# A change to a kernel

A Trainium2 kernel in raw Bass. Each change is traced through the code before it is run; then its result is given, and at the end why.

## The inputs

From the reference program:

~~~python
kernel_name = 'mk_adaln_d1_jaxref_r8_f5c877'
~~~

The reference program's inputs, by name, type and shape:

~~~text
L0_attn_x: float32 [8, 256, 128]
L0_attn_Wq: float32 [16, 128, 64]
L0_attn_Wk: float32 [16, 128, 64]
L0_attn_Wv: float32 [16, 128, 64]
L0_attn_Wp: float32 [1024, 128]
L0_attn_bp: float32 [128]
L0_attn_rel_table: float32 [33, 16]
L0_ffn_Wr: float32 [128, 8]
L0_ffn_br: float32 [8]
L0_ffn_W1: float32 [8, 128, 512]
L0_ffn_b1: float32 [8, 512]
L0_ffn_W2: float32 [8, 512, 128]
L0_ffn_b2: float32 [8, 128]
L0_ffn_gamma: float32 [128]
L0_ffn_beta: float32 [128]
L0_ffn_token_mask: int32 [4, 256]
L0_c: float32 [8, 128]
L0_wmod: float32 [128, 768]
~~~

## The kernel

This version passes the check below. Parts that the changes do not touch are left out, as marked.

~~~python
import concourse.bass as bass
from concourse import mybir
from contextlib import ExitStack
def adaln_attention_moe_kernel(nc, x, Wq, Wk, Wv, Wp, bp, rel_table, Wr, br, W1, b1, W2, b2,
                               gamma, beta, c, wmod, out):
    f32 = mybir.dt.float32
    f32r = mybir.dt.float32r
    bf16 = mybir.dt.bfloat16
    i32 = mybir.dt.int32
    ALU = mybir.AluOpType
    ACT = mybir.ActivationFunctionType
    X = mybir.AxisListType.X
    B, T, C = x.shape
    H, _, D = Wq.shape
    E, _, F = W1.shape
    P = 128
    REL = 16
    NT = B * T // P
    TPB = T // P
    assert (T, C, D, H, TPB) == (256, P, 64, 16, 2)
    CAP = -(-B * T * 5 // (4 * E))
    SLOTS = E * CAP
    TRASH = SLOTS
    NOWHERE = 2 * B * T
    SLOT_TILES = SLOTS // P
    PAIR = 2 * CAP // P
    HALF = CAP % P
    assert 2 * CAP == PAIR * P and 2 * HALF == P
    HG = 4
    NHG = H // HG
    GROUPS = B * NHG
    UNROLL = 2 * NHG
    FT = F // P
    EPS = 1e-5
    NEG = -1e30
    SCALE = float(D) ** -0.5
    BAND = P + T - 1
    BITS = 30
    DIGIT = 3
    ROUNDS = BITS // DIGIT
    CANDS = 2 ** DIGIT - 1
    ROUND_UNROLL = 5
    MODS = 6
    OUT_CHUNKS = 4
    SA, CA, GA, SB, CB, GB = range(MODS)
    ctx = ExitStack()
    with ctx:
        def sb(name, shape, dt=f32, within=ctx):
            return within.enter_context(nc.sbuf_tensor(name, shape, dt))
        def sem(name):
            return ctx.enter_context(nc.semaphore(name))
        mod_dram = nc.dram_tensor("mod_dram", [B, MODS * C], f32, kind="Internal").ap()
        band_dram = nc.dram_tensor("band_dram", [H, BAND], f32, kind="Internal").ap()
        h2_dram = nc.dram_tensor("h2_dram", [B * T, C], f32, kind="Internal").ap()
        ye_dram = nc.dram_tensor("ye_dram", [B * T * 2, C], f32, kind="Internal").ap()
# ... lines 56 to 70 left out
        NEWTON = 3
# ... lines 72 to 88 left out
        ngt_bf = sb("ngt_bf", [P, E], bf16)
        slot_i = sb("slot_i", [P, 3, 2, NT], i32)
        slot_f = sb("slot_f", [P, 2, 2, NT])
        lane_iota = sb("lane_iota", [P, P])
        tile_iota = sb("tile_iota", [P, SLOT_TILES])
        digit = sb("digit", [P, 2, 2, NT])
        held = sb("held", [P, 2, SLOT_TILES])
        token_of = sb("token_of", [P, 2, SLOT_TILES], i32)
        row_of = sb("row_of", [P, SLOT_TILES], i32)
        HI, LO = 0, 1
        attn = ExitStack()
        A_r = sb("A_r", [P, 2, H, C], f32r, attn)
        G_r = sb("G_r", [P, 2, H, C], f32r, attn)
        bias_sb = sb("bias_sb", [P, H, T], f32, attn)
        S2 = sb("S2", [P, 2, HG, P + T], f32, attn)
        rowmin = sb("rowmin", [P, 2, 2 * HG], f32, attn)
        rowsum = sb("rowsum", [P, 2, 2 * HG], f32, attn)
        rowinv = sb("rowinv", [P, 2, 2 * HG], f32, attn)
        oT = sb("oT", [P, T], f32, attn)
        h2_cur = sb("h2_cur", [P, TPB, C], f32, attn)
        h2T = sb("h2T", [P, T], f32, attn)
        stats2 = sb("stats2", [P, TPB, 6], f32, attn)
        mv2 = sb("mv2", [P, TPB, 2], f32, attn)
        nw2 = sb("nw2", [P, 4, TPB], f32, attn)
        gtmp = sb("gtmp", [P, 2, TPB, C], f32, attn)
        h_cur = sb("h_cur", [P, TPB, C], f32, attn)
        hTk = sb("hTk", [P, 2, 2, T], f32r, attn)
        start = ExitStack()
        wqk = sb("wqk", [P, 2, H, D], f32, start)
        wqT = sb("wqT", [P, H // 2, C], f32, start)
        wkT = sb("wkT", [P, H // 2, C], f32, start)
        wmod_sb = sb("wmod_sb", [P, MODS * C], f32, start)
        modrow = sb("modrow", [B, MODS, C], f32, start)
        gsign = sb("gsign", [B, 2, C], f32, start)
        band = sb("band", [H, BAND], f32, start)
        wv = sb("wv", [P, H, D], f32, start)
        wvT = sb("wvT", [P, H // 2, C], f32, start)
        wp_sb = sb("wp_sb", [P, H // 2, C], f32, start)
        start.close()
        h_r = sb("h_r", [P, 2, 2, TPB, C], f32r, attn)
        hTq = sb("hTq", [P, 2, 2, T], f32r, attn)
        kT = sb("kT", [P, 2, 2, HG, T], f32r, attn)
        uT = sb("uT", [P, 2, 2, HG, T], f32r, attn)
        pT0 = sb("pT0", [P, 2, 2, HG, T], f32r, attn)
        pT1 = sb("pT1", [P, 2, 2, HG, P], f32r, attn)
        tabT = sb("tabT", [H, 2 * REL + 1], f32, attn)
        cT = sb("cT", [P, B], f32, attn)
        silu = sb("silu", [P, 3, B], f32, attn)
        attn.close()
        w1_sb = sb("w1_sb", [P, E, F])
        w2_sb = sb("w2_sb", [P, E, FT, C])
        y_got = sb("y_got", [P, NT, 2, C])
        lane_is = sb("lane_is", [P, 2, NT, P], bf16)
        tile_is = sb("tile_is", [P, 2, NT, SLOT_TILES])
        tile_val = sb("tile_val", [P, 2, NT, 2, SLOT_TILES], bf16)
# ... lines 144 to 150 left out
        banks = ctx.enter_context(nc.psum_tensor("banks", [P, 8, 512], f32))
        KU, SP_, TP, OB, AUX, HT0 = (0, 1), (2, 3), (4, 5), 6, 7, 2
        ld_x0 = sem("ld_x0")
        ld_x, ld_w, ld_wp, ld_c, ld_mod, ld_tab, ld_small, ld_bias, st_band = (
            sem(n) for n in ("ld_x", "ld_w", "ld_wp", "ld_c", "ld_mod", "ld_tab", "ld_small",
                             "ld_bias", "st_band"))
        ld_w1, ld_w2 = sem("ld_w1"), sem("ld_w2")
        zero_set, zero_st = sem("zero_set"), sem("zero_st")
        id_set, id_made, band_made = sem("id_set"), sem("id_made"), sem("band_made")
        const_made = sem("const_made")
        silu_exp, silu_made = sem("silu_exp"), sem("silu_made")
        mod_ready, modrow_made, st_mod, ld_mod0, ld_modr = (
            sem(n) for n in ("mod_ready", "modrow_made", "st_mod", "ld_mod0", "ld_modr"))
        wt_ready, wt_high = sem("wt_ready"), sem("wt_high")
        wT_copied, wt_low = sem("wT_copied"), sem("wt_low")
        stats_made, hn_chain = sem("stats_made"), sem("hn_chain")
        hr_high, hr_low, hTk_high, hTq_made = sem("hr_high"), sem("hr_low"), sem("hTk_high"), sem("hTq_made")
        k_high, t_high, u_high = sem("k_high"), sem("t_high"), sem("u_high")
        hn_made = sem("hn_made")
        hcur_made, hT_ready, hT_copied = sem("hcur_made"), sem("hT_ready"), sem("hT_copied")
        k_ready, k_copied = sem("k_ready"), sem("k_copied")
        s_ready, biased, expd, normed = sem("s_ready"), sem("biased"), sem("expd"), sem("normed")
        t_ready, t_copied = sem("t_ready"), sem("t_copied")
        u_ready, u_copied = sem("u_ready"), sem("u_copied")
        o_ready, oT_copied = sem("o_ready"), sem("oT_copied")
        oN_ready, h2_made = sem("oN_ready"), sem("h2_made")
        h2T_ready, h2T_copied = sem("h2T_ready"), sem("h2T_copied")
        lg_ready, lg_copied = sem("lg_ready"), sem("lg_copied")
        inv_made = sem("inv_made")
        dve_chain = sem("dve_chain")
# ... lines 181 to 201 left out
        def both(ap):
            return ap.unsqueeze(1).to_broadcast([P, TPB, C])
        LAG_S, LAG_T, LAG_U, LAG_O = 2, 3, 4, 5
        TRANSPOSES, G_IN_STEP = (0, 1, 2, 3, 8, 9), ((), (8, 9), (10, 11, 12), (13,))
        CONSTS = 9 + CANDS
        W_BANK = (4, 5, 6, 7, 4, 5, 6, 7, 4, 5, 6, 4, 5, 6)
        STEPS = GROUPS + 2 * NHG + 1
        def each_slot_tile(ap):
            return ap.unsqueeze(3).to_broadcast([P, 2, NT, SLOT_TILES])
        def to_output(eng, tensor_tensor, s, scaled, made):
            n = NT // OUT_CHUNKS
            tiles, bs = slice(n * s, n * (s + 1)), slice(n * s // TPB, n * (s + 1) // TPB)
            part = hn[:, tiles, :].rearrange("p (b t) n -> p b t n", t=TPB)
            eng.wait_ge(fin_norm, n * (s + 1))
            tensor_tensor(part, part, ggb[:, bs, :].unsqueeze(2).to_broadcast([P, n // TPB, TPB, C]),
                          op=ALU.mult).then_inc(scaled, 1)
            eng.wait_ge(scaled, s % (OUT_CHUNKS - 1) + 1)
            tensor_tensor(out_sb[:, tiles, :], hn[:, tiles, :], xgb[:, tiles, :], op=ALU.add).then_inc(made, 1)
        def y_tiles(e):
            whole, mid = PAIR // 2, PAIR // 2
            if e % 2 == 0:
                return [(t, 0, P) for t in range(whole)] + [(mid, 0, HALF)]
            return [(mid, HALF, P)] + [(t, 0, P) for t in range(mid + 1, PAIR)]
        def flip(ap):
            return ap.rearrange("p (t n) -> p t n", n=P)[:, :, ::-1]
        def heads_of(q):
            k = (q - 4) if q < 8 else (q - 10)
            return slice(k % 2 + 8 * (k // 2), k % 2 + 8 * (k // 2) + 7, 2)
        class Links:
            def __init__(self, eng, chain, base=0, alone=False):
                self.eng, self.chain, self.count, self.alone = eng, chain, base, alone
            def __call__(self, ins):
                self.count = self.count + 1
                ins.then_inc(self.chain, 1)
                self.eng.wait_ge(self.chain, reached(self.eng, self.count) if self.alone else self.count)
        wait_register = {}
        def reached(eng, value):
            if not isinstance(value, int):
                if eng not in wait_register:
                    wait_register[eng] = eng.alloc_register("reached")
                eng.reg_mov(wait_register[eng], value)
                value = wait_register[eng]
            eng.wait_ge(id_made, 1)
            return value
        def pT_part(r, a, k):
            part = pT1[:, r, a, :, :] if k == 2 else pT0[:, r, a, 2 * k:2 * k + 2, :]
            return part.rearrange("p h t -> p (h t)")
        def w_at(at):
            return at // NHG
        def has(at, lag):
            return 0 <= at - lag < GROUPS
        def attention(eng, step):
            for m in range(UNROLL):
                step(m, m, m // NHG)
            with eng.Fori(1, GROUPS // UNROLL) as i:
                for j in range(UNROLL):
                    step(UNROLL * i + j, UNROLL + j, 2 * i + j // NHG)
            for m in range(GROUPS, STEPS):
                step(m, m, m // NHG)
        @block.sync
        def _(sp):
# ... lines 263 to 278 left out
            sp.dma_start(wv[:, :, :], Wv.rearrange("h c d -> c h d")).then_inc(ld_wp, 16)
            sp.dma_start(wp_sb[:, :, :], Wp.rearrange("(g p) n -> p g n", p=P)).then_inc(ld_wp, 16)
            sp.dma_start(mod[:, 2:, :, :].rearrange("p b a n -> p b (a n)"), mod_dram[2:, :].partition_broadcast(P)
                         ).then_inc(ld_modr, 16)
            for dst, src in ((gamma_bc, gamma), (beta_bc, beta), (br_bc, br)):
                sp.dma_start(dst[:, :], src.partition_broadcast(P)).then_inc(ld_small, 16)
            sp.dma_start(b2_bc[:, :, :], b2.partition_broadcast(P)).then_inc(ld_small, 16)
            sp.dma_start(wr_sb[:, :], Wr).then_inc(ld_small, 16)
# ... lines 287 to 301 left out
            for s in range(OUT_CHUNKS):
                sp.wait_ge(*((out_made, s + 1) if s < OUT_CHUNKS - 1 else (last_made, 1)))
                sp.dma_start(out.rearrange("b (t p) n -> p (b t) n", p=P)[:, n * s:n * (s + 1), :],
                             out_sb[:, n * s:n * (s + 1), :]).then_inc(st_out, 16)
            sp.wait_ge(st_out, 16 * OUT_CHUNKS)
        @block.gpsimd
        def _(pool):
# ... lines 309 to 336 left out
            def input_of(b):
                links = Links(pool, hn_chain, 4 * (b - 1))
                hb, xb = hn[:, 2 * b:2 * b + TPB, :], xr[:, 2 * b:2 * b + TPB, :]
                def each(ap):
                    return ap[:, 2 * b:2 * b + TPB].unsqueeze(2).to_broadcast([P, TPB, C])
                links(t_(hb, xb, each(mv[:, :, 0]), op=ALU.subtract))
                links(t_(hb, hb, each(rstd[:, :]), op=ALU.mult))
                links(t_(hb, hb, both(mod[:, b, CA, :]), op=ALU.mult))
                links(t_(hb, hb, both(mod[:, b, SA, :]), op=ALU.add))
            def step(m, at, w):
                if at == 0:
                    pool.wait_ge(stats_made, 1)
                    pool.wait_ge(ld_mod0, 16)
                if at == 1:
                    pool.wait_ge(ld_modr, 16)
                b = w - 2
                late = w_at(at) >= 2
                links = Links(pool, ln2_pool, LN2_POOL_LINKS * b, alone=True)
                def mods(k):
                    return mod[:, bass.ds(b, 1), k, :].to_broadcast([P, TPB, C])
                if at % NHG == 2 and late:
                    xb = xr[:, bass.ds(2 * b, TPB), :]
                    pool.wait_ge(attn_made, reached(pool, b + 1))
                    links(t_(gtmp[:, 1, :, :], gtmp[:, 0, :, :], mods(GA), op=ALU.mult))
                    t_(xb, xb, gtmp[:, 1, :, :], op=ALU.add).then_inc(x2_made, 1)
                if has(at, LAG_S):
                    n, r = m - LAG_S, at % 2
                    for k, (lo, hi) in enumerate(((0, P), (P, P + T))):
                        pool.wait_ge(inv_made, reached(pool, 2 * n + k + 1))
                        part = S2[:, r, :, lo:hi]
                        t_(part, part, rowinv[:, r, HG * k:HG * k + HG].unsqueeze(2)
                           .to_broadcast([P, HG, hi - lo]), op=ALU.mult).then_inc(normed, 1)
                if at % NHG == 0 and has(at, 0):
                    pool.wait_ge(hT_copied, reached(pool, w + 1))
                    if w_at(at) >= 2:
                        pool.wait_ge(s_ready, reached(pool, 3 * (m - 5) + 3))
                    for k in (HI, LO):
                        nc.gpsimd.tensor_copy(hTq[:, w_at(at) % 2, k, :].rearrange("p (t n) -> p t n", n=P),
                                              flip(hTk[:, w_at(at) % 2, k, :].bitcast(f32))).then_inc(hTq_made, 1)
                if at < B - 1:
                    input_of(at + 1)
                if at == B - 1:
                    nc.gpsimd.memset(hn[:, NT:, :], 0.0).then_inc(hn_chain, 4)
                if at % NHG == 3 and late:
                    links.count = LN2_POOL_LINKS * b + 1
                    pool.wait_ge(h2T_ready, reached(pool, w - 1))
                    pool.wait_ge(norm2_made, reached(pool, b + 1))
                    links(t_(gtmp[:, 1, :, :], gtmp[:, 0, :, :], mods(CB), op=ALU.mult))
                    t_(h2_cur[:, :, :], gtmp[:, 1, :, :], mods(SB), op=ALU.add).then_inc(h2_made, 1)
                    pool.wait_ge(h2_made, reached(pool, b + 2))
                    nc.gpsimd.tensor_copy(hn[:, bass.ds(2 * b, TPB), :], h2_cur[:, :, :]).then_inc(h2_kept, 1)
            attention(pool, step)
            pool.wait_ge(ld_small, 16 * 6)
            def per_batch(ap):
                return ap.unsqueeze(1).to_broadcast([P, B, C])
# ... lines 392 to 423 left out
        def _(act):
            act.dma_start(xr[:, 0:TPB, :], x[0].rearrange("(t p) n -> p t n", p=P)).then_inc(ld_x0, 16)
            act.dma_start(tabT[:, :], rel_table.rearrange("r h -> h r"), allow_slow_non_contiguous=True).then_inc(ld_tab, 16)
            act.dma_start(bp_bc[:, :], bp.partition_broadcast(P)).then_inc(ld_tab, 16)
            act.wait_ge(ld_c, 16)
            nc.scalar.activation(silu[:, 0, :], cT[:, :], ACT.Exp, scale=-1.0).then_inc(silu_exp, 1)
            def weights_out(q):
                act.wait_ge(wt_ready, q + 1)
                src = banks[:, W_BANK[q], :]
                if q in TRANSPOSES:
                    dst = {0: wqT, 1: wkT, 4: wvT}[q // 2][:, 4 * (q % 2):4 * (q % 2) + 4, :]
                    nc.scalar.activation(dst.rearrange("p g n -> p (g n)"), src, ACT.Copy).then_inc(wT_copied, 1)
                else:
                    dst = (A_r if q < 8 else G_r)[:, HI, heads_of(q), :]
                    nc.scalar.activation(dst, src.rearrange("p (g n) -> p g n", g=4), ACT.Copy,
                                         scale=SCALE if q < 8 else 1.0).then_inc(wt_high, 1)
            for q in range(8):
                weights_out(q)
            def step(m, at, w):
                def exps(ks):
                    if not has(at, LAG_S):
                        return
                    n, r = m - LAG_S, at % 2
                    for k in ks:
                        h = k % HG
                        part = S2[:, r, h, P:P + T] if k // HG else S2[:, r, h, 0:P]
                        act.wait_ge(biased, 2 * HG * n + k + 1)
                        nc.scalar.activation(part, part, ACT.Exp, scale=-1.0,
                                             bias=rowmin[:, r, k:k + 1],
                                             accum_out=rowsum[:, r, k:k + 1]).then_inc(expd, 1)
                def t_part(k):
                    if not has(at, LAG_T):
                        return
                    n, r = m - LAG_T, (at - LAG_T) % 2
                    act.wait_ge(t_ready, 3 * n + k + 1)
                    if at - LAG_T >= 2:
                        act.wait_ge(u_ready, 2 * (m - 5) + 2)
                    nc.scalar.activation(pT_part(r, HI, k), banks[:, TP[(3 * (at - LAG_T) + k) % 2], :],
                                         ACT.Copy).then_inc(t_high, 1)
                def u_part(k):
                    if not has(at, LAG_U):
                        return
                    n = m - LAG_U
                    act.wait_ge(u_ready, 2 * n + k + 1)
                    if at - LAG_U >= 2:
                        act.wait_ge(o_ready, m - 5)
                    nc.scalar.activation(uT[:, at % 2, HI, 2 * k:2 * k + 2, :].rearrange("p h t -> p (h t)"),
                                         banks[:, KU[k], :], ACT.Copy).then_inc(u_high, 1)
                exps((0, 1, 2, 3))
                u_part(0)
                exps((4, 5))
                t_part(0)
                u_part(1)
                exps((6, 7))
                t_part(1)
                t_part(2)
                if has(at, 0):
                    for k in range(2):
                        act.wait_ge(k_ready, 2 * m + k + 1)
                        if at >= 2:
                            act.wait_ge(s_ready, 3 * (m - 2) + 3)
                        nc.scalar.activation(
                            kT[:, at % 2, HI, 2 * k:2 * k + 2, :].rearrange("p h t -> p (h t)"),
                            banks[:, KU[k], :], ACT.Copy).then_inc(k_high, 1)
                if at < len(G_IN_STEP):
                    for q in G_IN_STEP[at]:
                        weights_out(q)
                if at % NHG == 0 and 2 <= w_at(at) < B + 2:
                    act.wait_ge(o_ready, m - 4)
                    nc.scalar.activation(oT[:, :].rearrange("p (t n) -> p t n", n=P),
                                         flip(banks[:, OB, 0:T]), ACT.Copy).then_inc(oT_copied, 1)
            attention(act, step)
            act.wait_ge(top_made, 1)
# ... lines 497 to 506 left out
            for t in range(NT):
                if t % n == 0:
                    act.wait_ge(ld_y[t // n], 16)
                nc.scalar.activation(y_got[:, t, 1, :], y_got[:, t, 1, :], ACT.Identity,
                                     scale=rv[:, G2, t:t + 1]).then_inc(fin_gated, 1)
            for t in range(NT):
                if t % n == 0:
                    act.wait_ge(fin_stats, t // n + 1)
                nc.scalar.activation(hn[:, t, :], hn[:, t, :], ACT.Identity, scale=rstd[:, t:t + 1],
                                     bias=rv[:, SPARE, t:t + 1]).then_inc(fin_norm, 1)
        @block.tensor
        def _(pe):
            mm, tr = nc.tensor.matmul, nc.tensor.transpose
            pe.wait_ge(const_made, CONSTS)
            pe.wait_ge(id_made, 1)
            def weights(q):
                if q in TRANSPOSES:
                    pe.wait_ge(ld_w if q < 4 else ld_wp, 32)
                    if q >= 8:
                        pe.wait_ge(wt_low, 2)
                    w_ = wqk[:, q // 2, :, :] if q < 4 else wv[:, :, :]
                elif q < 8:
                    pe.wait_ge(wT_copied, 4)
                else:
                    pe.wait_ge(wT_copied, 6)
                    pe.wait_ge(wt_low, 5 if q == 13 else 4)
                for g in range(4):
                    out_ = banks[:, W_BANK[q], g * P:(g + 1) * P]
                    if q in TRANSPOSES:
                        gg = 4 * (q % 2) + g
                        last = tr(out_, w_[:, 2 * gg:2 * gg + 2, :].rearrange("p h d -> p (h d)"), ident[:, :])
                        continue
                    h = range(H)[heads_of(q)][g]
                    lo = D * (h % 2)
                    l, r = (wkT, wqT) if q < 8 else (wvT, wp_sb)
                    last = mm(out_, l[lo:lo + D, h // 2, :], r[lo:lo + D, h // 2, :], start=True, stop=True)
                last.then_inc(wt_ready, 1)
            pe.wait_ge(silu_made, 1)
            pe.wait_ge(ld_mod, 16)
            for k, (lo, hi) in enumerate(((0, 512), (512, MODS * C))):
                mm(banks[0:B, k, 0:hi - lo], silu[:, 1, :], wmod_sb[:, lo:hi],
                   start=True, stop=True).then_inc(mod_ready, 1)
            for q in range(8):
# ... lines 550 to 553 left out
            last.then_inc(hT_ready, 1)
            def mm3(out_, l, r, start, stop):
                mm(out_, l(HI), r(HI), start=start, stop=False)
                mm(out_, l(HI), r(LO), start=False, stop=False)
                return mm(out_, l(LO), r(HI), start=False, stop=stop)
            def step(m, at, w):
                def scores(k):
                    if not has(at, LAG_S):
                        return
                    n, r, par = m - LAG_S, at % 2, (at - LAG_S) // NHG % 2
# ... lines 564 to 567 left out
                    if at - LAG_S > 0 or k == 2:
                        pe.wait_ge(biased, 8 * n + (-2, 0, 4)[k])
                    tile = 0 if k == 0 else 1
                    mm3(banks[:, SP_[(3 * at + k) % 2], :],
                        lambda a: hTq[:, par, a, tile * P:(tile + 1) * P],
                        lambda a: kT[:, r, a, :, 0:P] if k == 0 else kT[:, r, a, 2 * k - 2:2 * k, :],
                        True, True).then_inc(s_ready, 1)
                def transposed(k):
                    if not has(at, LAG_T):
                        return
                    n, r = m - LAG_T, (at - LAG_T) % 2
                    if k == 0:
                        pe.wait_ge(normed, 2 * n + 2)
                    if at == LAG_T and k < 2:
                        pe.wait_ge(wt_low, 6 + k)
                    if at - LAG_T > 0 or k == 2:
                        pe.wait_ge(t_copied, 3 * n + k - 1)
                    for q in range(4):
                        if k < 2:
                            h, t = 2 * k + q // 2, q % 2
                            src = S2[:, r, h, 0:P] if t == 0 else S2[:, r, h, P:2 * P]
                        else:
                            src = S2[:, r, q, 2 * P:3 * P]
                        last = tr(banks[:, TP[(3 * (at - LAG_T) + k) % 2], q * P:(q + 1) * P], src, ident[:, :])
                    last.then_inc(t_ready, 1)
                def weighted(k):
                    if not has(at, LAG_U):
                        return
                    n, r, par = m - LAG_U, at % 2, (at - LAG_U) // NHG % 2
                    if k == 0:
                        if (at - LAG_U) % NHG == 0:
                            pe.wait_ge(hr_low, w)
                        pe.wait_ge(t_copied, 3 * n + 3)
                    if has(at, 1):
                        pe.wait_ge(k_copied, 2 * (m - 1) + k + 1)
                    else:
                        pe.wait_ge(u_copied, 2 * (m - 5) + k + 1)
                    mm3(banks[:, KU[k], :], lambda a: h_r[:, par, a, 0, :],
                        lambda a: pT0[:, r, a, 2 * k:2 * k + 2, :], True, False)
                    mm3(banks[:, KU[k], :].rearrange("p (h t) -> p h t", h=2)[:, :, P:T],
                        lambda a: h_r[:, par, a, 1, :],
                        lambda a: pT1[:, r, a, 2 * k:2 * k + 2, :], False, True).then_inc(u_ready, 1)
                if at == 2 * NHG - 1:
                    pe.wait_ge(ld_small, 16 * 6)
# ... lines 612 to 617 left out
                transposed(1)
                if at % NHG == 0 and w_at(at) >= 2:
                    pe.wait_ge(h2_made, w - 1)
                    if w_at(at) < B:
                        pe.wait_ge(hT_copied, w + 1)
                    for t in range(TPB):
                        last = tr(banks[:, AUX, t * P:(t + 1) * P], h2_cur[:, t, :], ident[:, :])
                    last.then_inc(h2T_ready, 1)
                if at % NHG == 1 and w_at(at) >= 2:
                    pe.wait_ge(oT_copied, w - 1)
                    pe.wait_ge(lg_copied, w - 1)
                    for t in range(TPB):
                        last = tr(banks[:, AUX, T + t * P:T + (t + 1) * P], oT[:, t * P:(t + 1) * P],
                                  ident[:, :])
                    last.then_inc(oN_ready, 1)
                if has(at, LAG_O):
                    n, r, g = m - LAG_O, (at - LAG_O) % 2, (at - LAG_O) % NHG
                    if at == LAG_O:
                        pe.wait_ge(wt_low, 8)
                    pe.wait_ge(u_copied, 2 * n + 2)
                    if g == 0 and w_at(at) >= 2:
                        pe.wait_ge(oT_copied, w - 1)
                    for j in range(HG):
                        last = mm3(banks[:, OB, 0:T], lambda a: G_r[:, a, HG * g + j, :],
                                   lambda a: uT[:, r, a, j, :], g == 0 and j == 0, g == NHG - 1 and j == HG - 1)
                    last.then_inc(o_ready, 1)
                transposed(2)
                if at % NHG == 2 and w_at(at) < B:
                    pe.wait_ge(hcur_made, w + 2)
                    pe.wait_ge(hT_copied, w + 1)
                    if w_at(at) >= 2:
                        pe.wait_ge(attn_made, w - 1)
                    for t in range(TPB):
                        last = tr(banks[:, AUX, t * P:(t + 1) * P], h_cur[:, t, :], ident[:, :])
                    last.then_inc(hT_ready, 1)
                if has(at, 0):
                    if at % NHG == 0:
                        pe.wait_ge(hT_copied, w + 1)
                    if at == 0:
                        pe.wait_ge(wt_low, 4)
                    for k in range(2):
                        if has(at, LAG_U):
                            pe.wait_ge(u_copied, 2 * (m - LAG_U) + k + 1)
                        elif at >= 1:
                            pe.wait_ge(k_copied, 2 * (m - 1) + k + 1)
                        for j in range(2):
                            last = mm3(banks[:, KU[k], j * T:(j + 1) * T],
                                       lambda a: A_r[:, a, HG * (at % NHG) + 2 * k + j, :],
                                       lambda a: hTk[:, w_at(at) % 2, a, :], True, True)
                        last.then_inc(k_ready, 1)
                if at < len(G_IN_STEP):
                    for q in G_IN_STEP[at]:
                        weights(q)
                if at % NHG == 0 and w_at(at) >= 2:
                    pe.wait_ge(h2T_copied, w - 1)
                    for t in range(TPB):
                        last = mm(banks[:, AUX, T + t * E:T + (t + 1) * E], h2T[:, t * P:(t + 1) * P],
                                  wr_sb[:, :], start=True, stop=True)
                    last.then_inc(lg_ready, 1)
# ... lines 677 to 686 left out
            def prefix(bank, mask):
                out_ = banks[:, bank, 0:NT * E].rearrange("p (t e) -> p t e", e=E)
                last = mm(out_, before_bf[:, :], mask, start=True, stop=False)
                for t in range(NT - 1):
                    last = mm(out_[:, t + 1:, :], ones_bf[:, :],
                              mask[:, t:t + 1, :].to_broadcast([P, NT - 1 - t, E]),
                              start=False, stop=t == NT - 2)
                return last
# ... lines 695 to 709 left out
            def expert_in(q):
                pe.wait_ge(ld_xe[q], 16 * PAIR)
                for k in range(2):
                    if q >= 1:
                        pe.wait_ge(x_copied, 2 * (q - 1) + k + 1)
                    for t in range(4 * k, min(4 * k + 4, PAIR)):
                        last = tr(banks[:, k, (t % 4) * P:(t % 4 + 1) * P], xe_sb[:, q, t, :], ident[:, :])
                    last.then_inc(x_ready, 1)
            def first(e):
                pe.wait_ge(x_copied, 2 * (e // 2) + 2)
                pe.wait_ge(ld_w1, 16)
                for f in range(FT):
                    if e >= 1:
                        pe.wait_ge(gelu_done, FT * (e - 1) + f + 1)
                    mm(banks[:, 2 + f, 0:CAP], w1_sb[:, e, f * P:(f + 1) * P],
                       xeT[:, e // 2, CAP * (e % 2):CAP * (e % 2 + 1)],
                       start=True, stop=True).then_inc(f_ready, 1)
            def second(e):
                pe.wait_ge(gelu_done, FT * (e + 1))
                pe.wait_ge(ld_w2, 16)
                if e >= 2:
                    pe.wait_ge(y_copied, 2 * (e - 2) + 2)
                for k, (tile, first_row, end_row) in enumerate(y_tiles(e)):
                    lo = tile * P + first_row - CAP * (e % 2)
                    for f in range(FT):
                        last = mm(banks[first_row:end_row, 6 + e % 2, k * C:(k + 1) * C],
                                  gT[:, e % 2, f, lo:lo + end_row - first_row], w2_sb[:, e, f, :],
                                  start=f == 0, stop=f == FT - 1)
                last.then_inc(y_ready, 1)
# ... lines 739 to 746 left out
        def _(dve):
            v = nc.vector
            link = Links(dve, dve_chain)
            def rsqrt_ops(out_, z, a, var, variance):
                stt, ts = v.scalar_tensor_tensor, v.tensor_scalar
                yield lambda: ts(var, variance, EPS, None, op0=ALU.add)
                yield lambda: ts(a.bitcast(i32), var.bitcast(i32), 1, None, op0=ALU.logical_shift_right)
                yield lambda: ts(z.bitcast(i32), a.bitcast(i32), -1.0, float(0x5f3759df),
                                 op0=ALU.mult, op1=ALU.add)
                for k in range(NEWTON):
                    yield lambda k=k: stt(a, z, 0.25 ** k, z, op0=ALU.mult, op1=ALU.mult)
                    yield lambda: v.tensor_tensor(a, a, var, op=ALU.mult)
                    yield lambda: stt(z, a, -3.0, z, op0=ALU.add, op1=ALU.mult)
                yield lambda: ts(out_, z, (-0.5) ** NEWTON, None, op0=ALU.mult)
            def rsqrt(linked, out_, var, n):
                for op in rsqrt_ops(out_, nwt[:, 1, 0:n], nwt[:, 2, 0:n], nwt[:, 0, 0:n], var):
                    linked(op())
# ... lines 764 to 783 left out
            def statistics(lo, hi, out_):
                for t in range(lo, hi):
                    last = v.bn_stats(stats[:, t, :], xr[:, t, :])
                link(last)
                for t in range(lo, hi):
                    last = v.bn_aggr(mv[:, t, :], stats[:, t, :])
                link(last)
                rsqrt(link, out_, mv[:, lo:hi, 1], hi - lo)
            dve.wait_ge(ld_x0, 16)
            dve.wait_ge(ld_x, 16)
            statistics(0, NT, rstd_all[:, :])
            v.tensor_copy(rstd[:, :], rstd_all[:, :]).then_inc(stats_made, 1)
            def weight_low(q):
                dve.wait_ge(wt_high, q - 3 if q < 8 else q - 5)
                half = A_r if q < 8 else G_r
                v.scalar_tensor_tensor(half[:, LO, heads_of(q), :],
                                       banks[:, W_BANK[q], :].rearrange("p (g n) -> p g n", g=4),
                                       SCALE if q < 8 else 1.0, half[:, HI, heads_of(q), :].bitcast(f32),
                                       op0=ALU.mult, op1=ALU.subtract).then_inc(wt_low, 1)
            dve.wait_ge(ld_mod0, 16)
            for t in range(TPB):
                last = v.tensor_scalar(hn[:, t, :], xr[:, t, :], mv[:, t, 0:1], rstd_all[:, t:t + 1],
                                       op0=ALU.subtract, op1=ALU.mult)
            link(last)
            link(v.tensor_tensor(hn[:, 0:TPB, :], hn[:, 0:TPB, :], both(mod[:, 0, CA, :]), op=ALU.mult))
            v.tensor_tensor(h_cur[:, :, :], hn[:, 0:TPB, :], both(mod[:, 0, SA, :]), op=ALU.add
                            ).then_inc(hcur_made, 1)
            for q in range(4, 8):
                weight_low(q)
            dve.wait_ge(hT_ready, 1)
            v.tensor_copy(hTk[:, 0, HI, :], banks[:, HT0, 0:T]).then_inc(hTk_high, 1)
            dve.wait_ge(hTk_high, 1)
            v.tensor_tensor(hTk[:, 0, LO, :], banks[:, HT0, 0:T], hTk[:, 0, HI, :].bitcast(f32),
                            op=ALU.subtract).then_inc(hT_copied, 1)
            def ln2_ops(b):
                yield lambda: [v.bn_stats(stats2[:, t, :], xr[:, bass.ds(2 * b + t, 1), :]) for t in range(TPB)][-1]
                yield lambda: [v.bn_aggr(mv2[:, t, :], stats2[:, t, :]) for t in range(TPB)][-1]
                yield from rsqrt_ops(nw2[:, 1, :], nw2[:, 1, :], nw2[:, 2, :], nw2[:, 3, :], mv2[:, :, 1])
                yield lambda: [v.tensor_scalar(gtmp[:, 0, t, :], xr[:, bass.ds(2 * b + t, 1), :],
                                               mv2[:, t, 0:1], nw2[:, 1, t:t + 1],
                                               op0=ALU.subtract, op1=ALU.mult) for t in range(TPB)][-1]
            LN2_OPS = 7 + 3 * NEWTON
            ln2_left = {}
            def ln2(at, w, count=1):
                if at % NHG < 2 or w_at(at) < 2:
                    return
                b, key = w - 2, at // NHG
                if key not in ln2_left:
                    ln2_left[key] = list(ln2_ops(b))
                for _ in range(count):
                    done = LN2_OPS - len(ln2_left[key])
                    if done == LN2_OPS:
                        return
                    if done == 0:
                        dve.wait_ge(x2_made, reached(dve, b + 1))
                    else:
                        dve.wait_ge(ln2_dve, reached(dve, (LN2_OPS - 1) * b + done))
                    last = ln2_left[key].pop(0)()
                    last.then_inc(norm2_made if done == LN2_OPS - 1 else ln2_dve, 1)
            def step(m, at, w):
                def bias(k):
                    if not has(at, LAG_S):
                        return
                    n, r, g = m - LAG_S, at % 2, (at - LAG_S) % NHG
                    if at - LAG_S >= 2 and k == 0:
                        dve.wait_ge(t_ready, 3 * (m - 4) + 3)
                    bank = SP_[(3 * at + k) % 2]
                    dve.wait_ge(s_ready, reached(dve, 3 * n + k + 1))
                    if k == 0:
                        parts = [(banks[:, bank, h * P:(h + 1) * P], S2[:, r, h, 0:P],
                                  bias_sb[:, HG * g + h, P:T], h) for h in range(HG)]
                    else:
                        parts = [(banks[:, bank, (h % 2) * T:(h % 2 + 1) * T], S2[:, r, h, P:P + T],
                                  bias_sb[:, HG * g + h, :], HG + h) for h in (2 * k - 2, 2 * k - 1)]
                    for src, dst, row, col in parts:
                        v.tensor_tensor_reduce(out=dst, in0=src, in1=row, scale=-1.0, scalar=3e38,
                                               op0=ALU.add, op1=ALU.min,
                                               accum_out=rowmin[:, r, col:col + 1]).then_inc(biased, 1)
                def low(dst, src, high):
                    return v.tensor_tensor(dst, src, high.bitcast(f32), op=ALU.subtract)
                def t_low(k):
                    if not has(at, LAG_T):
                        return
                    n, r = m - LAG_T, (at - LAG_T) % 2
                    dve.wait_ge(t_high, 3 * n + k + 1)
                    low(pT_part(r, LO, k), banks[:, TP[(3 * (at - LAG_T) + k) % 2], :], pT_part(r, HI, k)
                        ).then_inc(t_copied, 1)
                def u_low(k):
                    if not has(at, LAG_U):
                        return
                    dve.wait_ge(u_high, 2 * (m - LAG_U) + k + 1)
                    part = [uT[:, at % 2, a, 2 * k:2 * k + 2, :].rearrange("p h t -> p (h t)") for a in (HI, LO)]
                    low(part[LO], banks[:, KU[k], :], part[HI]).then_inc(u_copied, 1)
                def inverse(k):
                    if not has(at, LAG_S):
                        return
                    n, r, part = m - LAG_S, at % 2, slice(HG * k, HG * k + HG)
                    dve.wait_ge(expd, 2 * HG * n + HG * (k + 1))
                    v.reciprocal(rowinv[:, r, part], rowsum[:, r, part]).then_inc(inv_made, 1)
                new = at % NHG == 2 and w_at(at) < B
                par = (w_at(at) + 1) % 2
                if new:
                    dve.wait_ge(hn_chain, 4 * (w + 1))
                    dve.wait_ge(hT_ready, w + 1)
                    dve.wait_ge(hr_low, w + 1)
# ... lines 889 to 894 left out
                bias(1)
                ln2(at, w)
                if at % NHG == 1 and has(at, 0):
                    if w_at(at) >= 2:
                        dve.wait_ge(u_ready, 2 * (m - 6) + 2)
                    v.tensor_copy(h_r[:, w_at(at) % 2, HI, :, :], h_cur[:, :, :]).then_inc(hr_high, 1)
                bias(2)
                ln2(at, w)
                if at % NHG == 1 and has(at, 0):
                    dve.wait_ge(hr_high, w + 1)
                    low(h_r[:, w_at(at) % 2, LO, :, :], h_cur[:, :, :], h_r[:, w_at(at) % 2, HI, :, :]
                        ).then_inc(hr_low, 1)
                u_low(0)
                ln2(at, w)
                t_low(0)
                ln2(at, w)
                inverse(0)
                u_low(1)
                ln2(at, w)
                t_low(1)
                if at % NHG == 0 and w_at(at) >= 2:
                    dve.wait_ge(h2T_ready, w - 1)
                    v.tensor_copy(h2T[:, :], banks[:, AUX, 0:T]).then_inc(h2T_copied, 1)
                ln2(at, w)
                inverse(1)
                if at % NHG == 1 and w_at(at) >= 2:
                    dve.wait_ge(oN_ready, w - 1)
                    v.tensor_tensor(gtmp[:, 0, :, :],
                                    banks[:, AUX, T:2 * T].rearrange("p (t n) -> p t n", t=TPB),
                                    both(bp_bc[:, :]), op=ALU.add).then_inc(attn_made, 1)
                t_low(2)
                ln2(at, w)
                if new:
                    dve.wait_ge(hT_ready, w + 2)
                    if w_at(at) >= 1:
                        dve.wait_ge(hTq_made, 2 * w)
                        dve.wait_ge(k_ready, 2 * (m - 3) + 2)
                    v.tensor_copy(hTk[:, par, HI, :], banks[:, AUX, 0:T]).then_inc(hTk_high, 1)
                if has(at, 0):
                    for k in range(2):
                        dve.wait_ge(k_high, 2 * m + k + 1)
                        part = [kT[:, at % 2, a, 2 * k:2 * k + 2, :].rearrange("p h t -> p (h t)")
                                for a in (HI, LO)]
                        low(part[LO], banks[:, KU[k], :], part[HI]).then_inc(k_copied, 1)
                        ln2(at, w)
                ln2(at, w, LN2_OPS if at % NHG == 3 else 1)
                if new:
                    dve.wait_ge(hTk_high, w + 2)
                    low(hTk[:, par, LO, :], banks[:, AUX, 0:T], hTk[:, par, HI, :]).then_inc(hT_copied, 1)
                if at < len(G_IN_STEP):
                    for q in G_IN_STEP[at]:
                        if q not in TRANSPOSES:
                            weight_low(q)
                if at % NHG == 0 and w_at(at) >= 2:
                    dve.wait_ge(lg_ready, w - 1)
                    v.tensor_tensor(lg[:, bass.ds(2 * (w - 2), TPB), :],
                                    banks[:, AUX, T:T + TPB * E].rearrange("p (t e) -> p t e", t=TPB),
                                    br_bc[:, :].unsqueeze(1).to_broadcast([P, TPB, E]),
                                    op=ALU.add).then_inc(lg_copied, 1)
            attention(dve, step)
            dve.wait_ge(lg_copied, B + 1)
            dve.wait_ge(h2_kept, B)
            dve.wait_ge(const_made, CONSTS)
            def r(k):
                return rt[:, k, :, :]
            def tok(k):
                return rv[:, k, :]
            def tok_e(k):
                return rv[:, k, :].unsqueeze(2).to_broadcast([P, NT, E])
            def best_expert(src, m_, oh):
                link(v.tensor_reduce(tok(m_), src, axis=X, op=ALU.max))
                link(v.tensor_tensor(r(SCORE), src, tok_e(m_), op=ALU.is_equal))
                link(v.tensor_tensor(r(TMP), r(SCORE), r(LOWFIRST), op=ALU.mult))
                link(v.tensor_reduce(tok(BEST), r(TMP), axis=X, op=ALU.max))
                link(v.tensor_tensor(r(oh), r(TMP), tok_e(BEST), op=ALU.is_equal))
# ... lines 970 to 982 left out
            SEARCH_LINKS = 5
# ... lines 984 to 1021 left out
            def twice(k):
                return rt[:, k:k + 1, :, :].to_broadcast([P, 2, NT, E])
# ... lines 1024 to 1075 left out
            def chunk_sums(s):
# ... lines 1077 to 1087 left out
                dve.wait_ge(fin_gated, n * (s + 1))
                v.tensor_tensor(hn[:, part, :], hn[:, part, :], y_got[:, part, 1, :], op=ALU.add).then_inc(fin_main, 1)
                yield
                dve.wait_ge(fin_main, 4 * s + 2)
# ... lines 1092 to 1104 left out
            def chunk_rstd(s):
                part = slice(n * s, n * (s + 1))
                ops = list(rsqrt_ops(rstd[:, part], nwt[:, 1, part], nwt[:, 2, part], nwt[:, 0, part], mv[:, part, 1]))
                dve.wait_ge(fin_main, 4 * s + 4)
                for k, op in enumerate(ops):
                    op().then_inc(fin_chain, 1)
                    yield
                    dve.wait_ge(fin_chain, len(ops) * s + k + 1)
                v.scalar_tensor_tensor(rv[:, SPARE, part], mv[:, part, 0], -1.0, rstd[:, part],
                                       op0=ALU.mult, op1=ALU.mult).then_inc(fin_stats, 1)
                yield
# ... lines 1116 to 1123 left out
_INS = ['L0_attn_x', 'L0_attn_Wq', 'L0_attn_Wk', 'L0_attn_Wv', 'L0_attn_Wp', 'L0_attn_bp',
        'L0_attn_rel_table', 'L0_ffn_Wr', 'L0_ffn_br', 'L0_ffn_W1', 'L0_ffn_b1', 'L0_ffn_W2',
        'L0_ffn_b2', 'L0_ffn_gamma', 'L0_ffn_beta', 'L0_c', 'L0_wmod']
_OUTS = [((8, 256, 128), 'float32')]
def kernel(**inputs):
# ... lines 1129 to 1134 left out
    for name in _INS:
        a = _np.ascontiguousarray(inputs[name])
        arrays[f"in_{name}_dram"] = a
        args.append(nc.dram_tensor(f"in_{name}_dram", a.shape, _mybir.dt.from_np(a.dtype), kind="ExternalInput").ap())
    for i, (shape, dtype) in enumerate(_OUTS):
        dt = _mybir.dt.from_np(_np.dtype(dtype))
        args.append(nc.dram_tensor(f"out_{i}_dram", shape, dt, kind="ExternalOutput").ap())
# ... lines 1142 to 1146 left out
~~~

## The check

Each version is built for the chip and then run in the instruction-level simulator with its race detector on. The run must end, and the outputs must be finite and agree with the reference within bounds. A version can fail by a data race, a semaphore race, a deadlock, NaN or inf, wrong values, a read of memory that it has not written, or a refusal by the build. The simulator fills memory that was never written with NaN and refuses most reads of bytes that still belong to an earlier tile.

## Change 1, to the kernel above

~~~diff
--- before.py
+++ after.py
@@ -98,7 +98,7 @@
         HI, LO = 0, 1
         attn = ExitStack()
         A_r = sb("A_r", [P, 2, H, C], f32r, attn)
-        G_r = sb("G_r", [P, 2, H, C], f32r, attn)
+        G = sb("G", [P, H, C], f32, attn)
         bias_sb = sb("bias_sb", [P, H, T], f32, attn)
         S2 = sb("S2", [P, 2, HG, P + T], f32, attn)
         rowmin = sb("rowmin", [P, 2, 2 * HG], f32, attn)
@@ -113,6 +113,8 @@
         gtmp = sb("gtmp", [P, 2, TPB, C], f32, attn)
         h_cur = sb("h_cur", [P, TPB, C], f32, attn)
         hTk = sb("hTk", [P, 2, 2, T], f32r, attn)
+        wp_sb = sb("wp_sb", [P, H // 2, C], f32, attn)
+        wvT = sb("wvT", [P, H // 2, C], f32, attn)
         start = ExitStack()
         wqk = sb("wqk", [P, 2, H, D], f32, start)
         wqT = sb("wqT", [P, H // 2, C], f32, start)
@@ -122,13 +124,11 @@
         gsign = sb("gsign", [B, 2, C], f32, start)
         band = sb("band", [H, BAND], f32, start)
         wv = sb("wv", [P, H, D], f32, start)
-        wvT = sb("wvT", [P, H // 2, C], f32, start)
-        wp_sb = sb("wp_sb", [P, H // 2, C], f32, start)
         start.close()
         h_r = sb("h_r", [P, 2, 2, TPB, C], f32r, attn)
         hTq = sb("hTq", [P, 2, 2, T], f32r, attn)
         kT = sb("kT", [P, 2, 2, HG, T], f32r, attn)
-        uT = sb("uT", [P, 2, 2, HG, T], f32r, attn)
+        uT = sb("uT", [P, 2, HG, T], f32, attn)
         pT0 = sb("pT0", [P, 2, 2, HG, T], f32r, attn)
         pT1 = sb("pT1", [P, 2, 2, HG, P], f32r, attn)
         tabT = sb("tabT", [H, 2 * REL + 1], f32, attn)
@@ -162,10 +162,10 @@
         mod_ready, modrow_made, st_mod, ld_mod0, ld_modr = (
             sem(n) for n in ("mod_ready", "modrow_made", "st_mod", "ld_mod0", "ld_modr"))
         wt_ready, wt_high = sem("wt_ready"), sem("wt_high")
-        wT_copied, wt_low = sem("wT_copied"), sem("wt_low")
+        wT_copied, wt_low, g_copied = sem("wT_copied"), sem("wt_low"), sem("g_copied")
         stats_made, hn_chain = sem("stats_made"), sem("hn_chain")
         hr_high, hr_low, hTk_high, hTq_made = sem("hr_high"), sem("hr_low"), sem("hTk_high"), sem("hTq_made")
-        k_high, t_high, u_high = sem("k_high"), sem("t_high"), sem("u_high")
+        k_high, t_high = sem("k_high"), sem("t_high")
         hn_made = sem("hn_made")
         hcur_made, hT_ready, hT_copied = sem("hcur_made"), sem("hT_ready"), sem("hT_copied")
         k_ready, k_copied = sem("k_ready"), sem("k_copied")
@@ -434,9 +434,9 @@
                     dst = {0: wqT, 1: wkT, 4: wvT}[q // 2][:, 4 * (q % 2):4 * (q % 2) + 4, :]
                     nc.scalar.activation(dst.rearrange("p g n -> p (g n)"), src, ACT.Copy).then_inc(wT_copied, 1)
                 else:
-                    dst = (A_r if q < 8 else G_r)[:, HI, heads_of(q), :]
+                    dst = A_r[:, HI, heads_of(q), :] if q < 8 else G[:, heads_of(q), :]
                     nc.scalar.activation(dst, src.rearrange("p (g n) -> p g n", g=4), ACT.Copy,
-                                         scale=SCALE if q < 8 else 1.0).then_inc(wt_high, 1)
+                                         scale=SCALE if q < 8 else 1.0).then_inc(wt_high if q < 8 else g_copied, 1)
             for q in range(8):
                 weights_out(q)
             def step(m, at, w):
@@ -467,8 +467,8 @@
                     act.wait_ge(u_ready, 2 * n + k + 1)
                     if at - LAG_U >= 2:
                         act.wait_ge(o_ready, m - 5)
-                    nc.scalar.activation(uT[:, at % 2, HI, 2 * k:2 * k + 2, :].rearrange("p h t -> p (h t)"),
-                                         banks[:, KU[k], :], ACT.Copy).then_inc(u_high, 1)
+                    nc.scalar.activation(uT[:, at % 2, 2 * k:2 * k + 2, :].rearrange("p h t -> p (h t)"),
+                                         banks[:, KU[k], :], ACT.Copy).then_inc(u_copied, 1)
                 exps((0, 1, 2, 3))
                 u_part(0)
                 exps((4, 5))
@@ -529,7 +529,9 @@
                     pe.wait_ge(wT_copied, 4)
                 else:
                     pe.wait_ge(wT_copied, 6)
-                    pe.wait_ge(wt_low, 5 if q == 13 else 4)
+                    pe.wait_ge(wt_low, 4)
+                    if q == 13:
+                        pe.wait_ge(g_copied, 1)
                 for g in range(4):
                     out_ = banks[:, W_BANK[q], g * P:(g + 1) * P]
                     if q in TRANSPOSES:
@@ -579,7 +581,7 @@
                     if k == 0:
                         pe.wait_ge(normed, 2 * n + 2)
                     if at == LAG_T and k < 2:
-                        pe.wait_ge(wt_low, 6 + k)
+                        pe.wait_ge(g_copied, 2 + k)
                     if at - LAG_T > 0 or k == 2:
                         pe.wait_ge(t_copied, 3 * n + k - 1)
                     for q in range(4):
@@ -633,13 +635,13 @@
                 if has(at, LAG_O):
                     n, r, g = m - LAG_O, (at - LAG_O) % 2, (at - LAG_O) % NHG
                     if at == LAG_O:
-                        pe.wait_ge(wt_low, 8)
+                        pe.wait_ge(g_copied, 4)
                     pe.wait_ge(u_copied, 2 * n + 2)
                     if g == 0 and w_at(at) >= 2:
                         pe.wait_ge(oT_copied, w - 1)
                     for j in range(HG):
-                        last = mm3(banks[:, OB, 0:T], lambda a: G_r[:, a, HG * g + j, :],
-                                   lambda a: uT[:, r, a, j, :], g == 0 and j == 0, g == NHG - 1 and j == HG - 1)
+                        last = mm(banks[:, OB, 0:T], G[:, HG * g + j, :], uT[:, r, j, :],
+                                  start=g == 0 and j == 0, stop=g == NHG - 1 and j == HG - 1)
                     last.then_inc(o_ready, 1)
                 transposed(2)
                 if at % NHG == 2 and w_at(at) < B:
@@ -794,11 +796,10 @@
             statistics(0, NT, rstd_all[:, :])
             v.tensor_copy(rstd[:, :], rstd_all[:, :]).then_inc(stats_made, 1)
             def weight_low(q):
-                dve.wait_ge(wt_high, q - 3 if q < 8 else q - 5)
-                half = A_r if q < 8 else G_r
-                v.scalar_tensor_tensor(half[:, LO, heads_of(q), :],
+                dve.wait_ge(wt_high, q - 3)
+                v.scalar_tensor_tensor(A_r[:, LO, heads_of(q), :],
                                        banks[:, W_BANK[q], :].rearrange("p (g n) -> p g n", g=4),
-                                       SCALE if q < 8 else 1.0, half[:, HI, heads_of(q), :].bitcast(f32),
+                                       SCALE, A_r[:, HI, heads_of(q), :].bitcast(f32),
                                        op0=ALU.mult, op1=ALU.subtract).then_inc(wt_low, 1)
             dve.wait_ge(ld_mod0, 16)
             for t in range(TPB):
@@ -868,12 +869,6 @@
                     dve.wait_ge(t_high, 3 * n + k + 1)
                     low(pT_part(r, LO, k), banks[:, TP[(3 * (at - LAG_T) + k) % 2], :], pT_part(r, HI, k)
                         ).then_inc(t_copied, 1)
-                def u_low(k):
-                    if not has(at, LAG_U):
-                        return
-                    dve.wait_ge(u_high, 2 * (m - LAG_U) + k + 1)
-                    part = [uT[:, at % 2, a, 2 * k:2 * k + 2, :].rearrange("p h t -> p (h t)") for a in (HI, LO)]
-                    low(part[LO], banks[:, KU[k], :], part[HI]).then_inc(u_copied, 1)
                 def inverse(k):
                     if not has(at, LAG_S):
                         return
@@ -904,12 +899,10 @@
                     dve.wait_ge(hr_high, w + 1)
                     low(h_r[:, w_at(at) % 2, LO, :, :], h_cur[:, :, :], h_r[:, w_at(at) % 2, HI, :, :]
                         ).then_inc(hr_low, 1)
-                u_low(0)
                 ln2(at, w)
                 t_low(0)
                 ln2(at, w)
                 inverse(0)
-                u_low(1)
                 ln2(at, w)
                 t_low(1)
                 if at % NHG == 0 and w_at(at) >= 2:
@@ -941,10 +934,6 @@
                 if new:
                     dve.wait_ge(hTk_high, w + 2)
                     low(hTk[:, par, LO, :], banks[:, AUX, 0:T], hTk[:, par, HI, :]).then_inc(hT_copied, 1)
-                if at < len(G_IN_STEP):
-                    for q in G_IN_STEP[at]:
-                        if q not in TRANSPOSES:
-                            weight_low(q)
                 if at % NHG == 0 and w_at(at) >= 2:
                     dve.wait_ge(lg_ready, w - 1)
                     v.tensor_tensor(lg[:, bass.ds(2 * (w - 2), TPB), :],
~~~

### Trace

1. Hunks in diff order.
- `G_r` [P,2,H,C] f32r becomes `G` [P,H,C] f32: 16384 to 8192 bytes a partition.
- `wp_sb` and `wvT` (4096 bytes each) move from `start` to `attn`, after `hTk`.
- `uT` loses its HI/LO axis and becomes f32: 16384 to 8192 bytes.
- Semaphore `g_copied` appears, `u_high` goes.
- ScalarE `weights_out` for q 10..13 writes `G` and increments `g_copied`; for q 4..7 still `wt_high`.
- ScalarE `u_part` writes `uT` and increments `u_copied`.
- TensorE: q=13 waits `g_copied` 1; `transposed` waits 2+k; the output product waits 4 and is one `mm` in place of three.
- VectorE: `weight_low` serves only q 4..7; `u_low` and the late `weight_low` calls go.

2. Layout, offsets from the base of `attn`. `A_r` 0-16384, `G` 16384-24576, `bias_sb` to 40960, `S2` to 53248, the three row buffers to 53440, `oT` 54464, `h2_cur` 55488, `h2T` 56512, the small ones to 56640, `gtmp` 58688, `h_cur` 59712, `hTk` 63808, `wp_sb` 67904, `wvT` 72000. Before, `hTk` ended at 72000. The saving on `G` equals the two moved buffers, so `start` begins at the same byte.

3. Does the overlay on `start` change? Relative to its base: `wqk` 0-8192, `wqT` and `wkT` to 16384, `wmod_sb` 19456, `modrow` 22528, `gsign` 23552, `band` 25084, `wv` 29184. Above it: `h_r` 0-4096, `hTq` 8192, `kT` 24576, `uT` 24576-32768, `pT0` from 32768. `pT0` now starts past `wv`, so it overlaps nothing early. `uT[0]` (24576-28672) covers the tail of `band` and most of `wv`; `uT[1]` covers the rest of `wv`.

4. Is `wv` dead at the first write of `uT`? It is read by the transposes q=8,9 in step 1, which increment `wt_ready`. ScalarE waits `wt_ready` 9 and 10 at the end of its step 1, and writes `uT[0]` in step 4. Ordered. ScalarE's HI write previously began at the same byte, over `band`, in the same step, so that order does not depend on the removed VectorE block.

5. Who fills the moved buffers? `wp_sb` comes from the DMA on `ld_wp`; q=8 waits `ld_wp` 32 on TensorE before q=10 reads it. `wvT` is filled by ScalarE for q=8,9; q=10 waits `wT_copied` 6, that is 4 for q 0..3 plus 2. Neither lies under a buffer of `attn` any longer.

6. Weight banks. `W_BANK` gives q=8→4, 9→5, 10→6, 11→4, 12→5, 13→6. q=10 needs q=6 out of bank 6: `wt_low` 4. q=11 and 12 reuse banks 4 and 5 after the copies of q=8 and 9: `wT_copied` 6. q=13 needs q=10 copied: `g_copied` 1. `transposed(0)` at step 3 uses bank 4 and waits 2 (q=10, 11); `transposed(1)` uses bank 5 and waits 3 (q=12). The output product at step 5 uses bank 6, and waits 4. `g_copied` is incremented on ScalarE in order 10, 11, 12, 13, each by its own instruction on completion, and the Trainium skill states that ScalarE's queue is strict FIFO.

7. Can these waits hang? TensorE issues q=10..12 at the end of step 2 without `g_copied`; ScalarE copies them at the end of its step 2; TensorE step 3 then passes 2 and 3 and issues q=13, which needs 1. ScalarE copies q=13 at the end of step 3; step 5 needs 4. `wt_high` and `wt_low` now end at 4; the printed waits ask at most 4. Part of `scores` and of `step` is left out, so a `wt_low` wait there cannot be checked.

8. `u_copied` by hand. Step 4: `weighted(0)` and `weighted(1)` give `u_ready` 1, 2; ScalarE copies `KU[0]`, `KU[1]` and gives `u_copied` 1, 2. The key products of step 4 wait 1 and 2 before overwriting these banks. Step 5 waits 2 for group 0. A middle step m=20, group 16: copies give 33 and 34; key products wait 33 and 34; the product at m=21 waits 34. Last group 31 at m=35: `u_copied` 64; the product at m=36 waits 64. In `weighted` at m=33, where `has(at, 1)` fails, the wait is 2·28+k+1 = 57+k, which covers group 28 from step 32. One engine increments it, so no mixed increments.

9. Could `uT` be overwritten under its reader? ScalarE waits `o_ready` m-5 before group m-4. At m=6 the count 1 means group 0 was consumed, the same half. That closes the write-after-read.

10. Does VectorE lose an order with the wait on `u_high`? Its `h_r` write waits `u_ready` directly. `t_low` follows `t_high`, and ScalarE waited `u_ready` 2(m-5)+2 before it. `bias` waits `t_ready` 3(m-4)+3, after `normed`, which protects `S2` and `rowinv`. `hTk` waits `hTq_made` and `k_ready`. `kT` LO follows `k_high`, after ScalarE's `s_ready` wait. No removed wait was the only guard.

11. `KU` collisions: key copies by VectorE end with `k_copied`, which the next `weighted` awaits; the value copies now involve only ScalarE, whose `u_copied` TensorE awaits. The Trainium skill warns that two engines on one bank and quadrant raise an error; every handover here has a wait.

12. The late overlay. With FT=4 (`2 + f` must stay below bank 6; F itself comes from an input shape), `w1_sb` covers `A_r` and `w2_sb` covers 16384-32768, now `G` plus half of `bias_sb`. Its DMA waits are left out. The previous `G_r` occupied that range, so a sound load had to follow the final output product; that product follows every `biased` through `expd`, `normed`, `t_ready`, `u_ready`. `lane_is` (49152-57344) now covers `oT`, `h2_cur`, `h2T`; the VectorE part waits `lg_copied` B+1 and `h2_kept` B, after their readers. The writers are not all printed.

13. Operands and values. `G[:, h, :]` is 128×128 f32, `uT[:, r, j, :]` 128×256 f32, output 256 columns of bank 6, with `start` only at g=0, j=0. Plain f32 products are already used for the weights. Three split products become one f32 product; HI plus LO represented the same value, so the result does not lose precision.

14. Forecast: no fault on the printed lines. The riskiest new access is TensorE's reuse of `KU` after ScalarE alone copies it, closed by `pe.wait_ge(u_copied, 2 * (m - LAG_U) + k + 1)`. The unprinted loads over the shifted `attn` region leave the residual doubt.

Verdict before the run: it passes the check (chance of passing: 89 in 100).

### Result

The version passed the check.

## Why change 1 passed

A near version read memory that it had not written, or went out of bounds:

~~~text
RuntimeError: Attempt to read data for sbuf tensor wvT (id: 69) accessed memory that's potentially conflicting with
  - pT0 (line 49, 
~~~

From that version to this one:

~~~diff
--- before.py
+++ after.py
@@ -115,4 +115,5 @@
         hTk = sb("hTk", [P, 2, 2, T], f32r, attn)
         wp_sb = sb("wp_sb", [P, H // 2, C], f32, attn)
+        wvT = sb("wvT", [P, H // 2, C], f32, attn)
         start = ExitStack()
         wqk = sb("wqk", [P, 2, H, D], f32, start)
@@ -124,5 +125,4 @@
         band = sb("band", [H, BAND], f32, start)
         wv = sb("wv", [P, H, D], f32, start)
-        wvT = sb("wvT", [P, H // 2, C], f32, start)
         start.close()
         h_r = sb("h_r", [P, 2, 2, TPB, C], f32r, attn)
~~~

The easiest place to break is `wvT`. Halving `uT` to 8192 bytes lets `pT0` begin 32768 bytes above the start of the `start` overlay, instead of 40960. In the near version `wvT` stood after `wv`, at 29184 to 33280, so its last 512 bytes lay under `pT0`.

`t_part(0)` writes `pT0` in step 3, after `transposed(0)`. TensorE issues q=13 only at the end of that step, and `heads_of(13)` gives heads 9, 11, 13, 15, so its last operand is `wvT[64:128, 7, :]`, at 32768 to 33280. The message names `wvT` and `pT0`; that q=13 is the read is likely, since no instruction is printed.

The deciding line is `wvT = sb("wvT", [P, H // 2, C], f32, attn)`, placed before `start`: no later `attn` buffer shares its bytes. `wv` then ends the overlay at 29184, below `pT0`.

In the kernel before the change the full `uT` lay over `wvT` (24576 to 40960). Its first write comes in step 4, after `u_ready`, which TensorE signals behind q=13. The rule comes from the code's layout and the message: bytes given to a second tensor must not be written before the first one's last read.

The trace in hindsight. Steps 3 and 5 decided it: `pT0` starts past `wv`, and neither moved buffer lies under an `attn` buffer. The offsets recount: `wv` ends at 29184, `uT` spans 24576 to 32768, and `u_copied` reaches 33 and 34 at m=20 and 64 at m=35. Step 14 ranked the `KU` reuse as riskiest, while the near version failed at the overlay that steps 3 and 5 had closed. Step 12 rested on a guessed `FT` and left-out load waits, and step 7 on left-out `scores` and `step` lines; the pass settles those doubts for the simulator only, and the chip was not run.

To carry over. When a buffer laid over a closed early scope shrinks, recompute the start of each buffer after it, and check that its first write follows the last read of every early tensor it now covers.
